# A change to a kernel

A Trainium2 kernel in raw Bass. Each change is traced through the code before it is run; then its result is given, and at the end why.

## The inputs

From the reference program:

~~~python
kernel_name = 'mk_conv_seq_d2_conv_nchw128_r4_8f1e76'
~~~

The reference program's inputs, by name, type and shape:

~~~text
x: float32 [8, 32, 32, 32]
L0_conv_ln1_g: float32 [32]
L0_conv_ln1_b: float32 [32]
L0_conv_scale: float32 [1]
L0_conv_q1: float32 [32, 32, 1, 1]
L0_conv_q3: float32 [32, 32, 3, 3]
L0_conv_k1: float32 [32, 32, 1, 1]
L0_conv_k3: float32 [32, 32, 3, 3]
L0_conv_v1: float32 [32, 32, 1, 1]
L0_conv_v3: float32 [32, 32, 3, 3]
L0_conv_o_w: float32 [32, 32, 1, 1]
L0_conv_ln2_g: float32 [32]
L0_conv_ln2_b: float32 [32]
L0_conv_g1: float32 [64, 32, 1, 1]
L0_conv_g3: float32 [64, 64, 3, 3]
L0_conv_i1: float32 [64, 32, 1, 1]
L0_conv_i3: float32 [64, 64, 3, 3]
L0_conv_r1: float32 [32, 64, 1, 1]
L1_conv_conv1_w: float32 [32, 32, 3, 3]
L1_conv_conv1_b: float32 [32]
L1_conv_conv2_w: float32 [32, 32, 3, 3]
L1_conv_conv2_b: float32 [32]
L1_conv_mask_w: float32 [32, 32, 3, 3]
L1_conv_mask_b: float32 [32]
L1_conv_q_w: float32 [32, 32, 1, 1]
L1_conv_q_b: float32 [32]
L1_conv_k_w: float32 [32, 32, 1, 1]
L1_conv_k_b: float32 [32]
L1_conv_v_w: float32 [32, 32, 1, 1]
L1_conv_v_b: float32 [32]
~~~

## The kernel

This version passes the check below. Parts that the changes do not touch are left out, as marked.

~~~python
from contextlib import ExitStack
import concourse.bass as bass
from concourse import mybir
F32 = mybir.dt.float32
BF16 = mybir.dt.bfloat16
ALU = mybir.AluOpType
ACT = mybir.ActivationFunctionType
AX = mybir.AxisListType
P = 128
B, C, H, W = 8, 32, 32, 32
PAIRS = B // 2
R = P // C
RH = H // R
BLK = RH * W
PW = W + 2
PLANE = (H + 2) * W
D = 4
EC = 64
# ... lines 19 to 21 left out
TH, TW = 4, 8
KH, KW = TH + 2, TW + 2
KEYS = KH * KW
TA, TB = RH // TH, W // TW
UNITS = 2 * TA * TB
UPB = UNITS // 2
KSLOT = 64
GI_BANKS = (1, 3, 2, 0)
K_EQ, K_HEAD, K_SELJ, K_AVG, K_ID, K_WIN = 0, 32, 160, 164, 292, 420
K_END = K_WIN + UPB * KEYS
V_BC1, V_BC2, V_BM, V_BQ, V_BK, V_BV, V_SCALE, V_LN, V_OW = 0, 1, 2, 3, 4, 5, 6, 7, 7 + 4 * W
V_END = V_OW + D * C
class Signal:
    def __init__(self, sem, per_pair, start):
        self.sem, self.per_pair, self.start = sem, per_pair, start
# ... lines 37 to 41 left out
    def done(self, pair):
        return self.at(pair, self.per_pair)
def build(nc, x, shape_consts, vectors, w1_qkv, w3_qkv, w1_gi, w3_gi, conv_w, l1_qkv, r1_t, out):
    with ExitStack() as ctx:
        def sb(name, shape, dt=F32):
            return ctx.enter_context(nc.sbuf_tensor(name, shape, dt))
        def sem(name):
            return ctx.enter_context(nc.semaphore(name))
# ... lines 50 to 53 left out
        ps = ctx.enter_context(nc.psum_tensor("ps", [P, 8, BANK], F32))
        kc = sb("kc", [P, K_END])
        vec = sb("vec", [P, V_END])
        w1a = sb("w1a", [C, 3 * C])
        w3a = sb("w3a", [C, 3, 3, 3 * C])
        w1b = sb("w1b", [EC, 2 * C])
        w3b = sb("w3b", [EC, 3, 2, 3 * EC])
        w_conv = sb("w_conv", [P, 3, 3, C])
        w_qk = sb("w_qk", [P, 3, 2, 2, C])
        w_v = sb("w_v", [P, 3, C])
        w_gi = sb("w_gi", [3 * C, 3, 2, EC])
        w_bd = sb("w_bd", [P, 3, P])
        w_r1 = sb("w_r1", [P, 2, C])
        ident_bf = sb("ident_bf", [P, P], BF16)
        win_bf = sb("win_bf", [P, UPB * KEYS], BF16)
        inv_scale = sb("inv_scale", [P, 1])
        half_bm = sb("half_bm", [P, 1])
# ... lines 71 to 73 left out
        x_res = sb("x_res", [P, 2, BLK])
# ... lines 75 to 80 left out
        sh_ln1 = sb("sh_ln1", [P, 2, PLANE])
        sh_ln2 = sb("sh_ln2", [3 * C, 2, PLANE])
        sh_x2 = sb("sh_x2", [P, 2, PLANE])
        sh_in = sb("sh_in", [P, 2, PLANE])
# ... lines 85 to 88 left out
        sc_m = sb("sc_m", [P, 2 * D, C])
        sc_d = sb("sc_d", [P, 2 * D])
        sm = sb("sm", [P, 4, 2 * D])
        mix_p = sb("mix_p", [P, 2, D, C])
        mix_s = sb("mix_s", [P, 2, C])
        mix = sb("mix", [P, 2, R, C])
        gate = sb("gate", [P, 4, BANK])
        gi = sb("gi", [P, 2, BANK])
        hn = sb("hn", [P, 2, BLK])
        hc = sb("hc", [P, 2, BLK])
        st6 = sb("st6", [P, 2, 6])
        st = sb("st", [P, 2, 2])
        sts = sb("sts", [P, 8, 2])
        th = sb("th", [P, 2 * BLK])
        msk = sb("msk", [P, 2 * BLK])
        omm = sb("omm", [P, 2 * BLK])
        xm = sb("xm", [P, 2, RH + 2, PW])
        q_bd = sb("q_bd", [P, UNITS, R, TH * TW])
        k_h = sb("k_h", [P, 2, RH + 2, PW])
        xw = sb("xw", [P, UNITS, KEYS])
        v_t = sb("v_t", [P, UNITS // 2, P])
        prob = sb("prob", [P, UNITS, KSLOT])
        table_in = sb("table_in", [P, 1])
        wsm = sb("wsm", [P, 3, UNITS])
        p_t = sb("p_t", [P, UNITS // 2 * R, 2, TH * TW])
# ... lines 114 to 122 stand in the diff
        g_sq = [signal("ln1_squares", 1), signal("ln2_squares", 1)]
        g_rs = [signal("ln1_rstd", 1), signal("ln2_rstd", 1)]
        planes_by = {n: {e: signal(f"{n}_planes_{e}", 16 * R if e == "dma" else 1, start=1)
                         for e in (("dma",) if n == "ln1" else ()) + ("dve", "act")}
                     for n in ("ln1", "ln2", "x2", "in")}
        g_qkt = signal("qkt_in_psum", 2)
        g_qkt_sb = signal("qkt_in_sbuf", 2)
        g_v4 = signal("v4_in_psum", 1, start=1)
        g_v4_sb = signal("v4_in_sbuf", 1)
        g_gram = signal("gram_in_psum", 1, start=1)
        g_score = signal("score_steps", 11)
        g_rep = signal("scores_by_head", 1)
        g_pexp = signal("head_exp", 1)
        g_y = signal("attn_out_in_psum", 1, start=1)
        g_x1 = signal("x1_done", 1)
        g_i = signal("gate_info_in_psum", 4, start=1)
        g_gelu = signal("gelu_done", 4)
        g_gi = signal("gated", 4, start=1)
        g_r1 = signal("r1_in_psum", 1, start=1)
        g_x2 = signal("x2_done", 1, start=1)
        g_xw = signal("key_windows", 2 * TA)
        g_c1 = signal("conv1_in_psum", 1, start=1)
        g_c1_sb = signal("conv1_in_sbuf", 1)
        g_in = signal("inorm_steps", 6)
        g_avg = signal("inorm_averages", 2, start=1)
# ... lines 148 to 162 left out
        g_sm = signal("window_softmax_steps", 5)
        g_we = signal("window_exp", 1)
        g_t = signal("probs_t_in_psum", 2, start=1)
        g_t_sb = signal("probs_t_in_sbuf", 4, start=1)
        g_pv = signal("window_out_in_psum", 1, start=1)
        g_o1 = signal("out1_in_sbuf", 1)
        g_res = signal("residual_steps", 2, start=1)
        g_fin = signal("final_steps", 3, start=1)
        g_out = signal("out_stored", 16 * R, start=1)
        block = ctx.enter_context(nc.Block())
        x_dram = x.rearrange("b c (r q) w -> r c b (q w)", r=R)
        out_dram = out.rearrange("b c (r q) w -> r c b (q w)", r=R)
        def alone(engine):
            engine.wait_ge(s_zero, Z_PADS)
        def is_first(pair):
            return isinstance(pair, int) and pair == 0
        def flat(t):
            return t.rearrange("p i m -> p (i m)")
        def plane(t):
            return t[:, :, :].rearrange("p i (y x) -> p i y x", x=W)
        def shift_copies(copy, src, planes, s, row_blocks):
            cut_left, cut_right = max(1 - s, 0), max(s - 1, 0)
            n = W - cut_left - cut_right
            for r in row_blocks:
                ins = copy(plane(planes)[C * s:C * s + C, :, 1 + RH * r:1 + RH * r + RH, cut_left:cut_left + n],
# ... lines 188 to 194 stand in the diff
                for r in range(R):
# ... lines 196 to 211 stand in the diff
                for r in range(R):
                    start = (1 + RH * r) * W
                    sp.dma_start(sh_ln1[C:2 * C, :, start:start + BLK], ln1_out[C * r:C * r + C])\
                      .then_inc(planes_by["ln1"]["dma"].sem, 16)
            def store(pair):
                alone(sp)
                sp.wait_ge(g_fin.sem, g_fin.done(pair))
                for r in range(R):
                    sp.dma_start(out_dram[r][:, bass.ts(pair, 2), :], out_s[C * r:C * r + C, :, :])\
                      .then_inc(g_out.sem, 16)
            def load_norm(pair):
                alone(sp)
# ... lines 224 to 231 stand in the diff
                    load_norm(pair + 3)
                if front:
                    load_res(pair + 2)
# ... lines 235 to 241 stand in the diff
            load_norm(2)
            ln1_planes(2)
            with sp.Fori(0, PAIRS - 3) as pair:
                step(pair, True, True)
            step(PAIRS - 3, True, False)
            step(PAIRS - 2, False, False)
            last = PAIRS - 1
            store(last)
# ... lines 250 to 260 stand in the diff
                nc.gpsimd.tensor_tensor(ln_s[n][:, 3, :], ln_s[n][:, 2, :], neg_half[:, :], ALU.pow)\
                  .then_inc(rs.sem, 1)
            def inorm_rstd(pair):
                pool.wait_ge(g_in.sem, g_in.at(pair, 6))
                nc.gpsimd.tensor_tensor(sts[:, 6, :], sts[:, 4, :], neg_half[:, 0:2], ALU.pow)\
                  .then_inc(g_inr.sem, 1)
            def residual(pair):
                pool.wait_ge(g_xm.sem, g_xm.at(pair, 1))
                pool.wait_ge(g_fin.sem, g_fin.before(pair))
                nc.gpsimd.tensor_tensor(omm[:, :], ones[:, :], msk[:, :], ALU.subtract)\
                  .then_inc(g_res.sem, 1)
                pool.wait_ge(g_o1.sem, g_o1.done(pair))
                pool.wait_ge(g_x2.sem, g_x2.done(pair))
                nc.gpsimd.tensor_tensor(res[:, :], out1[:, :], flat(x2[:, :, :]), ALU.add)\
                  .then_inc(g_res.sem, 1)
            def step(pair, front, norm):
                rstd(1, pair + 1)
                inorm_rstd(pair)
# ... lines 279 to 285 stand in the diff
            with pool.Fori(0, PAIRS - 3) as pair:
                step(pair, True, True)
            step(PAIRS - 3, True, False)
            step(PAIRS - 2, False, False)
            last = PAIRS - 1
            inorm_rstd(last)
# ... lines 292 to 297 stand in the diff
            for r in range(R):
                act.dma_start(w_bd[C * r:C * r + C, :, C * r:C * r + C], l1_qkv).then_inc(s_diag, 16)
            for h in range(2):
                act.dma_start(w_r1[EC * h:EC * h + EC, h, :], r1_t).then_inc(s_diag, 16)
            def squares(n, pair):
                g, sq = g_ln[n], g_sq[n]
                act.wait_ge(g.sem, g.at(pair, 2))
                nc.scalar.activation(ln_q[n][:, :, :], ln_c[n][:, :, :], ACT.Square).then_inc(sq.sem, 1)
            def act_copy(o, i):
                return nc.scalar.activation(o, i, ACT.Copy)
            def planes(name, src, dst, src_ready, reader, pair):
                act.wait_ge(src_ready.sem, src_ready.done(pair))
                act.wait_ge(reader.sem, reader.before(pair))
                if name != "ln1":
                    shift_copies(act_copy, src, dst, 1, (R - 1,))
                shift_copies(act_copy, src, dst, 2, range(R)).then_inc(planes_by[name]["act"].sem, 1)
            def qk_t_evac(pair, i):
                act.wait_ge(g_qkt.sem, g_qkt.at(pair, i + 1))
                act.wait_ge(g_gram.sem, g_gram.before(pair))
                nc.scalar.activation(qk_t[:, i, :], ps[:, i, :], ACT.Copy).then_inc(g_qkt_sb.sem, 1)
            def v4_evac(pair):
                act.wait_ge(g_v4.sem, g_v4.done(pair))
                act.wait_ge(g_y.sem, g_y.before(pair))
                nc.scalar.activation(v4[:, :, :].rearrange("p i m -> p (i m)"), ps[:, 2, :], ACT.Copy)\
                  .then_inc(g_v4_sb.sem, 1)
            def load_exp_table():
                nc.scalar.activation(table_in[:, :], vec[:, V_SCALE:V_SCALE + 1], ACT.Exp)
# ... lines 325 to 327 left out
            def gelu(pair, n):
                act.wait_ge(g_i.sem, g_i.at(pair, n + 1))
                act.wait_ge(g_gi.sem, g_gi.before(pair))
                nc.scalar.activation(gate[EC:P, n, :], ps[0:EC, GI_BANKS[n], :], ACT.Gelu).then_inc(g_gelu.sem, 1)
            def conv1_evac(pair):
                act.wait_ge(g_c1.sem, g_c1.done(pair))
                act.wait_ge(g_act.sem, g_act.before(pair))
                nc.scalar.activation(hc[:, :, :].rearrange("p i m -> p (i m)"), ps[:, 4, :], ACT.Identity,
                                     bias=vec[:, V_BC1:V_BC1 + 1]).then_inc(g_c1_sb.sem, 1)
            def tanh_mask(pair):
# ... lines 338 to 340 left out
                nc.scalar.activation(th[:, :], ps[:, 6, :], ACT.Tanh, bias=half_bm[:, 0:1], scale=0.5)\
                  .then_inc(g_th.sem, 1)
            def out1_evac(pair):
# ... lines 344 to 346 left out
                nc.scalar.activation(out1[:, :], ps[:, 7, :], ACT.Identity, bias=vec[:, V_BC2:V_BC2 + 1])\
                  .then_inc(g_o1.sem, 1)
            def q_evac(pair):
                act.wait_ge(g_q.sem, g_q.done(pair))
                act.wait_ge(g_s.sem, g_s.before(pair))
                for r in range(R // 2):
                    rows = slice(C * r, C * r + C)
                    nc.scalar.activation(q_bd[rows, :, r, :],
                                         ps[rows, 4, :].rearrange("p (u m) -> p u m", u=UNITS), ACT.Identity,
                                         bias=vec[rows, V_BQ:V_BQ + 1]).then_inc(g_q_sb.sem, 1)
            def k_evac(pair):
                act.wait_ge(g_k.sem, g_k.done(pair))
                for i in range(2):
                    nc.scalar.activation(k_h[:, i, :, :].rearrange("p y x -> p (y x)"),
                                         ps[:, 5 + i, 0:(RH + 2) * PW], ACT.Identity,
                                         bias=vec[:, V_BK:V_BK + 1]).then_inc(g_k_sb.sem, 1)
            def key_windows(pair):
                act.wait_ge(g_halo.sem, g_halo.done(pair))
                act.wait_ge(g_v.sem, g_v.before(pair))
                for ia in range(2 * TA):
                    i, a = ia // TA, ia % TA
                    for b in range(TB):
                        ins = nc.scalar.activation(
                            xw[:, TB * ia + b, :].rearrange("p (y x) -> p y x", x=KW),
                            xm[:, i, TH * a:TH * a + KH, TW * b:TW * b + KW], ACT.Copy)
                    ins.then_inc(g_xw.sem, 1)
            def window_exp(pair):
                act.wait_ge(g_sm.sem, g_sm.at(pair, 2))
                nc.scalar.activation(prob[:, :, 0:KEYS], prob[:, :, 0:KEYS], ACT.Exp).then_inc(g_we.sem, 1)
            def probs_t(pair):
                act.wait_ge(g_pv.sem, g_pv.before(pair))
                for t in range(2):
                    act.wait_ge(g_t.sem, g_t.at(pair, t + 1))
                    for h in range(2):
                        rows = slice(KSLOT * h, KSLOT * h + KSLOT)
# ... lines 382 to 389 stand in the diff
                planes("ln2", ln2_out, sh_ln2, g_ln[1], g_i, pair)
            def x2_planes(pair):
                planes("x2", x2, sh_x2, g_x2, g_c1, pair)
            def in_planes(pair):
                planes("in", act_in, sh_in, g_lr, g_c2, pair)
            def step(pair, front, norm):
                load_exp_table()
                squares(1, pair + 1)
                if front:
                    qk_t_evac(pair + 2, 0)
                conv1_evac(pair)
                if front:
                    qk_t_evac(pair + 2, 1)
                    head_exp(pair + 2)
                    v4_evac(pair + 2)
                in_planes(pair)
                ln2_planes(pair + 1)
                tanh_mask(pair)
                q_evac(pair)
                k_evac(pair)
                out1_evac(pair)
                key_windows(pair)
                if norm:
                    squares(0, pair + 3)
                window_exp(pair)
                gelu(pair + 1, 0)
                gelu(pair + 1, 1)
                probs_t(pair)
                gelu(pair + 1, 2)
                gelu(pair + 1, 3)
                if norm:
# ... lines 421 to 426 stand in the diff
            qk_t_evac(0, 1)
            v4_evac(0)
            head_exp(0)
            ln1_planes(1)
            squares(1, 0)
# ... lines 432 to 446 stand in the diff
            step(PAIRS - 2, False, False)
            last = PAIRS - 1
            conv1_evac(last)
            in_planes(last)
            tanh_mask(last)
            out1_evac(last)
            q_evac(last)
            k_evac(last)
            key_windows(last)
            window_exp(last)
# ... lines 457 to 483 stand in the diff
                return vec[:, V_LN + W * k:V_LN + W * k + W].unsqueeze(1).broadcast_to([P, 2 * RH, W])
            def ln_center(n, src, pair):
                g = g_ln[n]
                x3 = src.rearrange("p i (y x) -> p (i y) x", x=W)
                nc.vector.reduce_sum(ln_s[n][:, 0, :], x3, AX.X).then_inc(g.sem, 1)
                dve.wait_ge(g.sem, g.at(pair, 1))
                nc.vector.scalar_tensor_tensor(out=ln_c[n][:, :, :], in0=ln_per_row(n, 0), scalar=1.0 / W, in1=x3,
                                               op0=ALU.mult, op1=ALU.subtract).then_inc(g.sem, 1)
                dve.wait_ge(g.sem, g.at(pair, 2))
                nc.vector.tensor_tensor(ln_d[n][:, :, :], ln_c[n][:, :, :], ln_per_col(2 * n), ALU.mult).then_inc(g.sem, 1)
            def ln_var(n, pair):
                g, sq = g_ln[n], g_sq[n]
                dve.wait_ge(sq.sem, sq.done(pair))
                nc.vector.reduce_sum(ln_s[n][:, 1, :], ln_q[n][:, :, :], AX.X).then_inc(g.sem, 1)
                dve.wait_ge(g.sem, g.at(pair, 4))
                nc.vector.tensor_scalar(ln_s[n][:, 2, :], ln_s[n][:, 1, :], 1.0 / W, EPS, ALU.mult, ALU.add)\
                  .then_inc(g.sem, 1)
            def ln_apply(n, dst, name, pair):
                g, rs = g_ln[n], g_rs[n]
                dve.wait_ge(rs.sem, rs.done(pair))
                nc.vector.tensor_tensor(ln_d[n][:, :, :], ln_d[n][:, :, :], ln_per_row(n, 3), ALU.mult).then_inc(g.sem, 1)
                dve.wait_ge(g.sem, g.at(pair, 6))
                planes_read(name, pair)
                nc.vector.tensor_tensor(dst[:, :, :].rearrange("p i (y x) -> p (i y) x", x=W),
                                        ln_per_col(2 * n + 1), ln_d[n][:, :, :], ALU.subtract).then_inc(g.sem, 1)
# ... lines 509 to 512 left out
            def planes(name, src, dst, src_ready, reader, pair):
                dve.wait_ge(src_ready.sem, src_ready.done(pair))
                dve.wait_ge(reader.sem, reader.before(pair))
                if name == "ln1":
                    shift_copies(nc.vector.tensor_copy, src, dst, 3, range(R))
                else:
                    shift_copies(nc.vector.tensor_copy, src, dst, 1, range(R - 1))
                shift_copies(nc.vector.tensor_copy, src, dst, 0, range(R)).then_inc(planes_by[name]["dve"].sem, 1)
            def ln1_center(pair):
                dve.wait_ge(g_xn.sem, g_xn.done(pair))
                ln_center(0, x_norm[:, :, :], pair)
            def ln1_apply(pair):
                ln_apply(0, ln1_out, "ln1", pair)
                planes("ln1", ln1_out, sh_ln1, g_ln[0], g_v4, pair)
# ... lines 527 to 529 left out
            def head_scores(pair):
                g = g_score
                dve.wait_ge(g_gram.sem, g_gram.done(pair))
                eq = kc[:, K_EQ:K_EQ + C].unsqueeze(1).broadcast_to([P, 2 * D, C])
                nc.vector.tensor_tensor(sc_m[:, :, :], ps[:, 3, 0:2 * P].rearrange("p (e c) -> p e c", c=C),
                                        eq, ALU.mult).then_inc(g.sem, 1)
                dve.wait_ge(g.sem, g.at(pair, 1))
                nc.vector.reduce_sum(sc_d[:, :], sc_m[:, :, :], AX.X).then_inc(g.sem, 1)
            def head_max(pair):
                g = g_score
                dve.wait_ge(g_rep.sem, g_rep.done(pair))
                nc.vector.tensor_scalar(sm[:, 0, :], ps[:, 3, 2 * P:2 * P + 2 * D], inv_scale[:, 0:1], None,
                                        ALU.mult).then_inc(g.sem, 1)
# ... lines 543 to 546 left out
            def head_mix(pair):
# ... lines 548 to 551 left out
                nc.vector.reciprocal(sm[:, 3, 4:6], sm[:, 3, 2:4]).then_inc(g.sem, 1)
                dve.wait_ge(g.sem, g.at(pair, 7))
                nc.vector.tensor_tensor(sm3[0], sm3[2], per_image(4), ALU.mult).then_inc(g.sem, 1)
                dve.wait_ge(g.sem, g.at(pair, 8))
                for i in range(2):
                    p_b = sm[:, 0, D * i:D * i + D].unsqueeze(2).broadcast_to([P, D, C])
                    ow = vec[:, V_OW:V_OW + D * C].rearrange("p (e o) -> p e o", o=C)
                    mul = nc.vector.tensor_tensor(mix_p[:, i, :, :], ow, p_b, ALU.mult)
# ... lines 560 to 564 left out
                sel = kc[:, K_SELJ:K_SELJ + R].unsqueeze(2).broadcast_to([P, R, C])
                for i in range(2):
                    mul = nc.vector.tensor_tensor(mix[:, i, :, :], sel,
                                                  mix_s[:, i, :].unsqueeze(1).broadcast_to([P, R, C]), ALU.mult)
                mul.then_inc(g.sem, 1)
            def ln2_center(pair):
                dve.wait_ge(g_y.sem, g_y.done(pair))
                dve.wait_ge(g_x.sem, g_x.done(pair))
                nc.vector.tensor_tensor(flat(x1[:, :, :]), ps[:, 3, :], flat(x_res[:, :, :]), ALU.add)\
                  .then_inc(g_x1.sem, 1)
                dve.wait_ge(g_x1.sem, g_x1.done(pair))
                ln_center(1, x1[:, :, :], pair)
            def ln2_apply(pair):
                ln_apply(1, ln2_out, "ln2", pair)
                planes("ln2", ln2_out, sh_ln2, g_ln[1], g_i, pair)
            def gated(pair, n):
                dve.wait_ge(g_gelu.sem, g_gelu.at(pair, n + 1))
                dve.wait_ge(g_r1.sem, g_r1.before(pair))
                nc.vector.tensor_tensor(gi[EC * (n % 2):EC * (n % 2) + EC, n // 2, :], ps[EC:P, GI_BANKS[n], :],
                                        gate[EC:P, n, :], ALU.mult).then_inc(g_gi.sem, 1)
# ... lines 585 to 603 left out
            def inorm_mean(pair):
# ... lines 605 to 610 left out
                for i in range(2):
                    ins = nc.vector.scalar_tensor_tensor(
                        out=sts[:, 2, i:i + 1], in0=sts[:, 1, i:i + 1], scalar=sts[:, 1, i:i + 1],
                        in1=st[:, i, 1:2], op0=ALU.mult, op1=ALU.add)
                ins.then_inc(g.sem, 1)
            def inorm_var(pair):
# ... lines 617 to 621 left out
                for i in range(2):
                    ins = nc.vector.tensor_scalar(hn[:, i, :], hc[:, i, :], sts[:, 0, i:i + 1], sts[:, 6, i:i + 1],
                                                  ALU.subtract, ALU.mult)
                ins.then_inc(g_act.sem, 1)
            def lrelu(pair):
# ... lines 627 to 630 left out
                nc.vector.scalar_tensor_tensor(out=flat(act_in[:, :, :]), in0=flat(hn[:, :, :]), scalar=SLOPE,
                                               in1=flat(hn[:, :, :]), op0=ALU.mult, op1=ALU.max)\
                  .then_inc(g_lr.sem, 1)
            def masked(pair):
                dve.wait_ge(g_th.sem, g_th.done(pair))
                nc.vector.tensor_scalar(msk[:, :], th[:, :], 0.5, 0.5, ALU.mult, ALU.add).then_inc(g_xm.sem, 1)
                dve.wait_ge(g_xm.sem, g_xm.at(pair, 1))
                dve.wait_ge(g_v.sem, g_v.before(pair))
                nc.vector.tensor_tensor(xm[:, :, 1:1 + RH, 1:1 + W],
                                        msk[:, :].rearrange("p (i y x) -> p i y x", i=2, x=W),
                                        act_in[:, :, :].rearrange("p i (y x) -> p i y x", x=W), ALU.mult).then_inc(g_xm.sem, 1)
                dve.wait_ge(g_xm.sem, g_xm.at(pair, 2))
                for r in range(R - 1):
                    nc.vector.tensor_copy(xm[C * r + C:C * r + 2 * C, :, 0, :], xm[C * r:C * r + C, :, RH, :])
                    ins = nc.vector.tensor_copy(xm[C * r:C * r + C, :, RH + 1, :],
                                                xm[C * r + C:C * r + 2 * C, :, 1, :])
                ins.then_inc(g_halo.sem, 1)
            def q_evac(pair):
                dve.wait_ge(g_q.sem, g_q.done(pair))
                dve.wait_ge(g_s.sem, g_s.before(pair))
                for r in range(R // 2, R):
                    rows = slice(C * r, C * r + C)
                    nc.vector.tensor_scalar(q_bd[rows, :, r, :],
                                            ps[rows, 4, :].rearrange("p (u m) -> p u m", u=UNITS),
                                            vec[rows, V_BQ:V_BQ + 1], None, ALU.add).then_inc(g_q_sb.sem, 1)
# ... lines 656 to 661 left out
            def window_softmax(pair):
                g = g_sm
                sims = ps[:, 5:7, 0:UPB * KEYS].rearrange("p b (u k) -> p b u k", k=KEYS)
                pr4 = prob[:, :, 0:KEYS].rearrange("p (b u) k -> p b u k", b=2)
# ... lines 666 to 673 left out
            def window_probs(pair):
                g = g_sm
                dve.wait_ge(g_we.sem, g_we.done(pair))
                nc.vector.reduce_sum(wsm[:, 1, :], prob[:, :, 0:KEYS], AX.X).then_inc(g.sem, 1)
                dve.wait_ge(g.sem, g.at(pair, 3))
                nc.vector.reciprocal(wsm[:, 2, :], wsm[:, 1, :]).then_inc(g.sem, 1)
                dve.wait_ge(g.sem, g.at(pair, 4))
                nc.vector.tensor_tensor(prob[:, :, 0:KEYS], prob[:, :, 0:KEYS], wsm[:, 2, :].unsqueeze(2)
                                        .broadcast_to([P, UNITS, KEYS]), ALU.mult)\
                  .then_inc(g.sem, 1)
            def final(pair):
# ... lines 685 to 687 left out
                nc.vector.scalar_tensor_tensor(out=dif[:, :], in0=ps[:, 5, :], scalar=vec[:, V_BV:V_BV + 1],
# ... lines 689 to 691 left out
                nc.vector.tensor_tensor(dif[:, :], dif[:, :], omm[:, :], ALU.mult).then_inc(g.sem, 1)
# ... lines 693 to 695 left out
            def x2_all(pair):
                x2_sum(pair)
                planes("x2", x2, sh_x2, g_x2, g_c1, pair)
            def lrelu_all(pair):
                lrelu(pair)
                planes("in", act_in, sh_in, g_lr, g_c2, pair)
            def step(pair, front, norm):
                ln2_center(pair + 1)
                ln_var(1, pair + 1)
                inorm(pair)
                inorm_mean(pair)
                if front:
                    head_scores(pair + 2)
                inorm_var(pair)
                if front:
                    head_max(pair + 2)
                lrelu_all(pair)
                ln2_apply(pair + 1)
                if front:
                    head_mix(pair + 2)
                masked(pair)
                q_evac(pair)
                if norm:
                    ln1_center(pair + 3)
                    ln_var(0, pair + 3)
                window_softmax(pair)
                v_evac(pair)
                if norm:
                    ln1_apply(pair + 3)
                window_probs(pair)
                gated(pair + 1, 0)
                gated(pair + 1, 1)
                gated(pair + 1, 2)
                gated(pair + 1, 3)
                x2_all(pair + 1)
# ... lines 731 to 757 stand in the diff
            step(PAIRS - 2, False, False)
            last = PAIRS - 1
            inorm(last)
            inorm_mean(last)
            inorm_var(last)
            lrelu_all(last)
            masked(last)
            q_evac(last)
            window_softmax(last)
            v_evac(last)
            window_probs(last)
            final(last)
# ... lines 770 to 776 stand in the diff
                        at, q = 3 * C * (2 * d + m), C * (s + d)
                        nc.tensor.matmul(ps[q:q + C, 0, at:at + 3 * C], w1a[:, C * m:C * m + C],
                                         w3a[:, s, m, :], start=True, stop=True)
            for s in range(3):
                mm = nc.tensor.matmul(ps[C * s:C * s + C, 2, 0:3 * C], w1a[:, 2 * C:3 * C], w3a[:, s, 2, :],
                                      start=True, stop=True)
            mm.then_inc(s_fold, 1)
            for m in range(2):
                for s in range(3):
# ... lines 786 to 794 stand in the diff
                        mm = nc.tensor.matmul(ps[C * r:C * r + C, bank, :], weight(dy),
                                              plane(planes)[:, :, RH * r + dy:RH * r + dy + RH, 0:W],
                                              start=(dy == 0), stop=(dy == 2))
                return mm
            def planes_ready(name, pair):
                for g in planes_by[name].values():
                    pe.wait_ge(g.sem, g.done(pair))
            def qk(pair, i):
                planes_ready("ln1", pair)
                if i == 1 and not is_first(pair):
                    pe.wait_ge(g_x2.sem, g_x2.before(pair - 1))
                for h in range(2):
                    for d in range(0, D, 2):
                        to = ps[:, i, 2 * P * h:2 * P * h + 2 * P]\
                            .rearrange("p (m d c) -> p d m c", m=2, d=D)[:, d:d + 2, :, :]
                        for dy in range(3):
                            at = W * (H // 2 * h + dy) + d
                            mm = nc.tensor.matmul(to, sh_ln1[:, i, at:at + D * P - D + 1:D],
                                                  w_qk[:, dy, :, :, :].rearrange("p d m c -> p (d m c)"),
                                                  start=(dy == 0), stop=(dy == 2), skip_group_check=True)
                mm.then_inc(g_qkt.sem, 1)
            def v_by_head(pair):
                xs = plane(sh_ln1)
                for dy in range(3):
                    for d in range(D):
                        mm = nc.tensor.matmul(ps[C * d:C * d + C, 2, :], w_v[:, dy, :],
# ... lines 821 to 823 left out
            def gram(pair):
                if not is_first(pair):
                    pe.wait_ge(g_x1.sem, g_x1.done(pair - 1))
# ... lines 827 to 833 left out
            def by_head(pair):
                pe.wait_ge(g_score.sem, g_score.at(pair, 2))
                nc.tensor.matmul(ps[:, 3, 2 * P:2 * P + 2 * D], kc[:, K_HEAD:K_HEAD + P], sc_d[:, :],
# ... lines 837 to 849 left out
            def gate_info(pair, i):
                xs = plane(sh_ln2)
                planes_ready("ln2", pair)
                pe.wait_ge(g_x1.sem, g_x1.done(pair))
                for h in range(2):
                    for dy in range(3):
                        y = H // 2 * h + dy
                        mm = nc.tensor.matmul(ps[:, GI_BANKS[2 * i + h], :],
                                              w_gi[:, dy, :, :].rearrange("p m o -> p (m o)"),
                                              xs[:, i, y:y + H // 2, 0:W], start=(dy == 0), stop=(dy == 2))
                    mm.then_inc(g_i.sem, 1)
            def reduce_1(pair):
                pe.wait_ge(g_gi.sem, g_gi.done(pair))
                for r in range(R):
                    mm = nc.tensor.matmul(ps[C * r:C * r + C, 1, :], w_r1[:, r // 2, :],
                                          gi[:, :, BLK * (r % 2):BLK * (r % 2) + BLK], start=True, stop=True)
                mm.then_inc(g_r1.sem, 1)
            def conv1(pair):
                planes_ready("x2", pair)
                pe.wait_ge(g_t_sb.sem, g_t_sb.before(pair))
                block_conv(sh_x2, 4, lambda dy: w_conv[:, 0, dy, :]).then_inc(g_c1.sem, 1)
            def average_mean(pair):
                avg = kc[:, K_AVG:K_AVG + P]
# ... lines 873 to 875 left out
            def average_var(pair):
                avg = kc[:, K_AVG:K_AVG + P]
                pe.wait_ge(g_in.sem, g_in.at(pair, 5))
                nc.tensor.matmul(ps[:, 5, 2:4], avg, sts[:, 2, :], start=True, stop=True).then_inc(g_avg.sem, 1)
            def mask_conv(pair):
                planes_ready("in", pair)
                block_conv(sh_in, 6, lambda dy: w_conv[:, 2, dy, :]).then_inc(g_mk.sem, 1)
            def conv2(pair):
                block_conv(sh_in, 7, lambda dy: w_conv[:, 1, dy, :]).then_inc(g_c2.sem, 1)
            def window_q(pair):
                pe.wait_ge(g_xm.sem, g_xm.done(pair))
                for ia in range(2 * TA):
                    i, a = ia // TA, ia % TA
                    rhs = xm[:, i, 1 + TH * a:1 + TH * a + TH, 1:1 + W]\
                        .rearrange("p y (b x) -> p b y x", x=TW)
                    mm = nc.tensor.matmul(ps[:, 4, P * ia:P * ia + P], w_bd[:, 0, :], rhs, start=True, stop=True)
                mm.then_inc(g_q.sem, 1)
            def window_k(pair):
# ... lines 894 to 896 left out
                for i in range(2):
                    mm = nc.tensor.matmul(ps[:, 5 + i, 0:(RH + 2) * PW], w_bd[:, 1, :],
                                          xm[:, i, :, :].rearrange("p y x -> p (y x)"), start=True, stop=True)
                mm.then_inc(g_k.sem, 1)
            def window_v(pair):
# ... lines 902 to 904 left out
                for u in range(UNITS):
                    half, t = u % 2, u // 2
                    mm = nc.tensor.matmul(ps[KSLOT * half:KSLOT * half + KEYS, (7, 4)[t // 4],
                                             P * (t % 4):P * (t % 4) + P],
                                          xw[:, u, :], w_bd[:, 2, :], start=True, stop=True)
                mm.then_inc(g_v.sem, 1)
            def window_scores(pair):
                pe.wait_ge(g_q_sb.sem, g_q_sb.done(pair))
                pe.wait_ge(g_k_sb.sem, g_k_sb.done(pair))
                for bank in range(2):
                    nc.tensor.matmul(ps[:, 5 + bank, 0:UPB * KEYS], ident_bf[:, :], win_bf[:, :],
                                     start=True, stop=False, skip_group_check=True)
                for r in range(0, R, 2):
                    rows = slice(C * r, C * r + 2 * C)
                    for u in range(UNITS):
                        i, a, b = u // (TA * TB), u // TB % TA, u % TB
                        at = KEYS * (u % UPB)
                        mm = nc.tensor.matmul(ps[rows, 5 + u // UPB, at:at + KEYS],
                                              q_bd[:, u, r:r + 2, :].rearrange("p r m -> p (r m)"),
# ... lines 924 to 926 left out
            def probs_transposed(pair):
                pe.wait_ge(g_sm.sem, g_sm.done(pair))
                pe.wait_ge(g_v_sb.sem, g_v_sb.done(pair))
                for t in range(UNITS // 2):
                    mm = nc.tensor.transpose(ps[:, (7, 4)[t // 4], P * (t % 4):P * (t % 4) + P],
                                             prob[:, 2 * t:2 * t + 2, :].rearrange("p u k -> p (u k)"),
                                             kc[:, K_ID:K_ID + P])
                    if t % 4 == 3:
                        mm.then_inc(g_t.sem, 1)
            def window_out(pair):
                alone(pe)
                pe.wait_ge(g_t_sb.sem, g_t_sb.done(pair))
                for r in range(R):
                    o = ps[C * r:C * r + C, 5, :].rearrange("p (i a y b x) -> p i a b y x", i=2, a=TA, b=TB, x=TW)
                    for t in range(UNITS // 2):
                        i, a, b = t // (TA * TB // 2), t // (TB // 2) % TA, 2 * (t % (TB // 2))
                        mm = nc.tensor.matmul(o[:, i, a, b:b + 2, :, :], v_t[:, t, C * r:C * r + C],
                                              p_t[:, R * t + r, :, :].rearrange("p h m -> p (h m)"),
                                              start=True, stop=True)
                mm.then_inc(g_pv.sem, 1)
            def step(pair, front, norm):
                attn_out(pair + 1)
                if front:
                    qk(pair + 2, 0)
                conv1(pair)
                if front:
                    qk(pair + 2, 1)
                average_mean(pair)
                if front:
                    gram(pair + 2)
                average_var(pair)
                if front:
                    by_head(pair + 2)
                    v_by_head(pair + 2)
                mask_conv(pair)
                conv2(pair)
                if front:
                    front_read(pair + 2)
                window_q(pair)
                window_k(pair)
                window_scores(pair)
                window_v(pair)
                gate_info(pair + 1, 0)
                probs_transposed(pair)
# ... lines 971 to 980 stand in the diff
            qk(1, 1)
            v_by_head(1)
# ... lines 983 to 991 stand in the diff
            step(PAIRS - 2, False, False)
            last = PAIRS - 1
            conv1(last)
            average_mean(last)
            average_var(last)
            mask_conv(last)
            conv2(last)
            window_q(last)
            window_k(last)
            window_scores(last)
            window_v(last)
            probs_transposed(last)
            window_out(last)
def shape_constants():
    import numpy as np
    p = np.arange(P)
    c = np.zeros((P, K_END), np.float32)
    c[:, K_EQ:K_EQ + C] = p[:, None] % C == np.arange(C)
    c[:, K_HEAD:K_HEAD + P] = (p[:, None] // C == p // C) & (p[:, None] % C // D == p % C // D)
    c[:, K_SELJ:K_SELJ + R] = p[:, None] % D == np.arange(R)
    c[:, K_AVG:K_AVG + P] = (p[:, None] % C == p % C) / R
    c[:, K_ID:K_ID + P] = np.eye(P)
    y, x = p[:, None] % (TH * TW) // TW, p[:, None] % TW
    ky, kx = np.arange(KEYS) // KW, np.arange(KEYS) % KW
    near = (ky >= y) & (ky <= y + 2) & (kx >= x) & (kx <= x + 2)
    c[:, K_WIN:K_END] = np.tile(np.where(near, 0.0, -1e30), (1, UPB))
    return c
def kernel(**inputs):
# ... lines 1020 to 1025 left out
    def by_partition(v):
        return np.tile(v.reshape(C, 1), (R, 1))
# ... lines 1028 to 1032 left out
    o_rows = np.tile(np.repeat(o_rows.reshape(C // D, D * C), D, axis=0), (R, 1))
    arrays = {
        "x": a["x"],
        "shape_consts": shape_constants(),
        "vectors": np.concatenate(
# ... lines 1038 to 1040 left out
        "w1_qkv": np.concatenate([L0[k].reshape(C, C) for k in ("q1", "k1", "v1")], axis=1),
        "w3_qkv": np.stack([taps(L0[k]) for k in ("q3", "k3", "v3")], axis=2)
                    .transpose(1, 0, 2, 3, 4).reshape(C, 3, 3, 3 * C),
        "w1_gi": np.concatenate([L0[k].reshape(EC, C) for k in ("g1", "i1")], axis=1),
        "w3_gi": np.stack([taps(L0[k]) for k in ("g3", "i3")], axis=2)
                   .transpose(1, 0, 2, 3, 4).reshape(EC, 3, 2, 3 * EC),
        "conv_w": np.stack([taps(L1[k]).reshape(3 * C, 3, C) for k in ("conv1_w", "conv2_w", "mask_w")], axis=1),
        "l1_qkv": np.stack([L1[k].reshape(C, C).T for k in ("q_w", "k_w", "v_w")], axis=1),
        "r1_t": L0["r1"].reshape(C, EC).T,
# ... lines 1050 to 1059 left out
~~~

## The check

Each version is built for the chip and then run in the instruction-level simulator with its race detector on. The run must end, and the outputs must be finite and agree with the reference within bounds. A version can fail by a data race, a semaphore race, a deadlock, NaN or inf, wrong values, a read of memory that it has not written, or a refusal by the build. The simulator fills memory that was never written with NaN and refuses most reads of bytes that still belong to an earlier tile.

## Change 1, to the kernel above

~~~diff
--- before.py
+++ after.py
@@ -114,9 +114,10 @@
         out1 = sb("out1", [P, 2 * BLK])
         res = sb("res", [P, 2 * BLK])
         dif = sb("dif", [P, 2 * BLK])
-        s_consts, s_w, s_diag = sem("s_consts"), sem("s_w"), sem("s_diag")
-        s_zero, s_zero_bd = sem("s_zero"), sem("s_zero_bd")
-        s_fold, s_wready = sem("s_fold"), sem("s_wready")
+        s_consts, s_vec = sem("shape_consts_loaded"), sem("vectors_loaded")
+        s_w, s_diag = sem("fold_weights_loaded"), sem("other_weights_loaded")
+        s_zero, s_zero_bd, s_late = sem("planes_cleared"), sem("weights_cleared"), sem("window_buffers_cleared")
+        s_fold, s_wready = sem("folds_in_psum"), sem("constants_prepared")
         g_xn = signal("x_for_norm_loaded", 16 * R)
         g_x = signal("x_for_sum_loaded", 16 * R)
         g_ln = [signal("ln1_steps", 7), signal("ln2_steps", 7)]
@@ -188,7 +189,8 @@
                            src[C * r:C * r + C, :, :].rearrange("p i (y x) -> p i y x", x=W)
                            [:, :, :, cut_right:cut_right + n])
             return ins
-        Z_PADS = 7
+        Z_LN1, Z_LN2, Z_X2, Z_IN, Z_PADS = 3, 4, 5, 6, 7
+        W_QKV, W_ALL = 3, 8
         @block.sync
         def _(sp):
             def load(dst, loaded, pair):
@@ -196,16 +198,12 @@
                     sp.dma_start(dst[C * r:C * r + C, :, :],
                                  x_dram[r][:, bass.ts(pair, 2), :]).then_inc(loaded.sem, 16)
             load(x_norm, g_xn, 0)
-            sp.dma_start(vec[:, :], vectors).then_inc(s_consts, 16)
-            sp.dma_start(w1a[:, :], w1_qkv).then_inc(s_w, 16)
-            sp.dma_start(w3a[:, :, :, :], w3_qkv).then_inc(s_w, 16)
+            sp.dma_start(vec[:, :], vectors).then_inc(s_vec, 16)
             sp.dma_start(w1b[:, :], w1_gi).then_inc(s_w, 16)
             sp.dma_start(w3b[:, :, :, :], w3_gi).then_inc(s_w, 16)
             for g in signals:
                 if g.start:
                     sp.sem_inc(g.sem, g.start)
-            sp.wait_ge(s_zero, Z_PADS)
-            load(x_res, g_x, 0)
             def ln1_planes(pair):
                 sp.wait_ge(g_v4.sem, g_v4.before(pair))
                 sp.wait_ge(g_ln[0].sem, g_ln[0].done(pair))
@@ -224,8 +222,9 @@
                 sp.wait_ge(g_ln[0].sem, g_ln[0].at(pair - 1, 2))
                 load(x_norm, g_xn, pair)
             def load_res(pair):
-                alone(sp)
-                sp.wait_ge(g_x1.sem, g_x1.done(pair - 1))
+                if not is_first(pair):
+                    alone(sp)
+                    sp.wait_ge(g_x1.sem, g_x1.done(pair - 1))
                 load(x_res, g_x, pair)
             def step(pair, front, norm):
                 if norm:
@@ -235,7 +234,9 @@
                 if norm:
                     ln1_planes(pair + 3)
                 store(pair)
+            sp.wait_ge(s_zero, Z_LN1)
             ln1_planes(0)
+            load_res(0)
             load_norm(1)
             ln1_planes(1)
             load_res(1)
@@ -250,11 +251,10 @@
             sp.wait_ge(g_out.sem, g_out.done(last))
         @block.gpsimd
         def _(pool):
-            for t in (sh_ln1, sh_ln2, sh_x2, sh_in, xm):
-                nc.gpsimd.memset(t[:], 0.0).then_inc(s_zero, 1)
             nc.gpsimd.memset(neg_half[:, :], -0.5).then_inc(s_zero, 1)
             nc.gpsimd.memset(ones[:, :], 1.0).then_inc(s_zero, 1)
-            pool.wait_ge(s_zero, Z_PADS)
+            def clear(t):
+                nc.gpsimd.memset(t[:], 0.0).then_inc(s_zero, 1)
             def rstd(n, pair):
                 g, rs = g_ln[n], g_rs[n]
                 pool.wait_ge(g.sem, g.at(pair, 5))
@@ -279,7 +279,13 @@
                 residual(pair)
                 if norm:
                     rstd(0, pair + 3)
+            clear(sh_ln1)
+            pool.wait_ge(s_zero, 1)
             rstd(0, 0)
+            clear(sh_ln2)
+            clear(sh_x2)
+            clear(sh_in)
+            clear(xm)
             rstd(0, 1)
             rstd(1, 0)
             rstd(0, 2)
@@ -292,6 +298,8 @@
             residual(last)
         @block.scalar
         def _(act):
+            act.dma_start(w1a[:, :], w1_qkv).then_inc(s_w, 16)
+            act.dma_start(w3a[:, :, :, :], w3_qkv).then_inc(s_w, 16)
             act.dma_start(kc[:, :], shape_consts).then_inc(s_consts, 16)
             act.wait_ge(s_zero_bd, 3)
             act.dma_start(w_conv[0:3 * C, :, :, :], conv_w).then_inc(s_diag, 16)
@@ -382,8 +390,7 @@
                         nc.scalar.activation(p_t[rows, 4 * R * t:4 * R * t + 4 * R, h, :],
                                              ps[rows, (7, 4)[t], :].rearrange("p (q m) -> p q m", m=TH * TW),
                                              ACT.Copy).then_inc(g_t_sb.sem, 1)
-            act.wait_ge(s_consts, 32)
-            act.wait_ge(s_wready, 8)
+            act.wait_ge(s_vec, 16)
             def ln1_planes(pair):
                 planes("ln1", ln1_out, sh_ln1, g_ln[0], g_v4, pair)
             def ln2_planes(pair):
@@ -421,6 +428,7 @@
                     ln1_planes(pair + 3)
                 x2_planes(pair + 1)
             squares(0, 0)
+            act.wait_ge(s_zero, Z_LN1)
             ln1_planes(0)
             squares(0, 1)
             qk_t_evac(0, 0)
@@ -432,15 +440,18 @@
             qk_t_evac(1, 0)
             qk_t_evac(1, 1)
             v4_evac(1)
+            act.wait_ge(s_zero, Z_PADS)
             ln2_planes(0)
             head_exp(1)
+            squares(0, 2)
             gelu(0, 0)
             gelu(0, 1)
-            squares(0, 2)
             gelu(0, 2)
             gelu(0, 3)
+            ln1_planes(2)
             x2_planes(0)
-            ln1_planes(2)
+            act.wait_ge(s_wready, W_ALL)
+            act.wait_ge(s_late, 5)
             with act.Fori(0, PAIRS - 3) as pair:
                 step(pair, True, True)
             step(PAIRS - 3, True, False)
@@ -457,27 +468,31 @@
             probs_t(last)
         @block.vector
         def _(dve):
-            for t in (w_bd, w_r1, w_conv):
+            for t in (w_bd, w_r1, w_conv, ps[:, 0, 0:12 * C], ps[:, 2, 0:3 * C]):
                 nc.vector.memset(t[:], 0.0).then_inc(s_zero_bd, 1)
-            for t in (ps, q_bd, prob, p_t):
-                nc.vector.memset(t[:], 0.0).then_inc(s_zero_bd, 1)
-            dve.wait_ge(s_consts, 32)
-            nc.vector.tensor_copy(ident_bf[:, :], kc[:, K_ID:K_ID + P]).then_inc(s_wready, 1)
-            nc.vector.tensor_copy(win_bf[:, :], kc[:, K_WIN:K_END]).then_inc(s_wready, 1)
-            nc.vector.reciprocal(inv_scale[:, :], vec[:, V_SCALE:V_SCALE + 1]).then_inc(s_wready, 1)
-            nc.vector.tensor_scalar(half_bm[:, :], vec[:, V_BM:V_BM + 1], 0.5, None, ALU.mult)\
-              .then_inc(s_wready, 1)
-            dve.wait_ge(s_fold, 2)
-            qk_f = ps[:, 0, 0:12 * C].rearrange("p (d m y o) -> p d m y o", d=2, m=2, o=C)
-            for d in range(2):
-                nc.vector.tensor_copy(w_qk[:, :, d, :, :].rearrange("p y m o -> p m y o"), qk_f[:, d])\
+            dve.wait_ge(s_vec, 16)
+            def folded_qkv():
+                dve.wait_ge(s_fold, 1)
+                qk_f = ps[:, 0, 0:12 * C].rearrange("p (d m y o) -> p d m y o", d=2, m=2, o=C)
+                for d in range(2):
+                    nc.vector.tensor_copy(w_qk[:, :, d, :, :].rearrange("p y m o -> p m y o"), qk_f[:, d])\
+                      .then_inc(s_wready, 1)
+                nc.vector.tensor_copy(w_v[:, :, :], ps[:, 2, 0:3 * C].rearrange("p (y o) -> p y o", o=C))\
                   .then_inc(s_wready, 1)
-            nc.vector.tensor_copy(w_v[:, :, :], ps[:, 2, 0:3 * C].rearrange("p (y o) -> p y o", o=C))\
-              .then_inc(s_wready, 1)
-            gi_f = ps[0:3 * C, 1, 0:6 * EC].rearrange("p (m y o) -> p m y o", m=2, o=EC)
-            nc.vector.tensor_copy(w_gi[:, :, :, :].rearrange("p y m o -> p m y o"), gi_f).then_inc(s_wready, 1)
-            dve.wait_ge(s_wready, 8)
-            dve.wait_ge(s_zero, Z_PADS)
+            def other_constants():
+                dve.wait_ge(s_fold, 2)
+                gi_f = ps[0:3 * C, 1, 0:6 * EC].rearrange("p (m y o) -> p m y o", m=2, o=EC)
+                nc.vector.tensor_copy(w_gi[:, :, :, :].rearrange("p y m o -> p m y o"), gi_f).then_inc(s_wready, 1)
+                nc.vector.reciprocal(inv_scale[:, :], vec[:, V_SCALE:V_SCALE + 1]).then_inc(s_wready, 1)
+                nc.vector.tensor_scalar(half_bm[:, :], vec[:, V_BM:V_BM + 1], 0.5, None, ALU.mult)\
+                  .then_inc(s_wready, 1)
+                dve.wait_ge(s_consts, 16)
+                nc.vector.tensor_copy(ident_bf[:, :], kc[:, K_ID:K_ID + P]).then_inc(s_wready, 1)
+                nc.vector.tensor_copy(win_bf[:, :], kc[:, K_WIN:K_END]).then_inc(s_wready, 1)
+                dve.wait_ge(s_wready, W_ALL)
+            def clear_window_buffers():
+                for t in (q_bd, prob, p_t, ps[:, 4, :], ps[:, 7, :]):
+                    nc.vector.memset(t[:], 0.0).then_inc(s_late, 1)
             def ln_per_row(n, k):
                 return ln_s[n][:, k, :].unsqueeze(2).broadcast_to([P, 2 * RH, W])
             def ln_per_col(k):
@@ -731,27 +746,32 @@
                 final(pair)
             ln1_center(0)
             ln_var(0, 0)
+            folded_qkv()
+            dve.wait_ge(s_zero, Z_LN1)
             ln1_apply(0)
+            other_constants()
             ln1_center(1)
             ln_var(0, 1)
+            clear_window_buffers()
             head_scores(0)
             head_max(0)
             head_mix(0)
             ln1_apply(1)
             ln2_center(0)
             ln_var(1, 0)
+            dve.wait_ge(s_zero, Z_PADS)
             ln2_apply(0)
             head_scores(1)
             head_max(1)
             head_mix(1)
+            ln1_center(2)
+            ln_var(0, 2)
             gated(0, 0)
             gated(0, 1)
-            ln1_center(2)
-            ln_var(0, 2)
+            ln1_apply(2)
             gated(0, 2)
             gated(0, 3)
             x2_all(0)
-            ln1_apply(2)
             with dve.Fori(0, PAIRS - 3) as pair:
                 step(pair, True, True)
             step(PAIRS - 3, True, False)
@@ -770,7 +790,7 @@
         @block.tensor
         def _(pe):
             pe.wait_ge(s_w, 64)
-            pe.wait_ge(s_zero_bd, 4)
+            pe.wait_ge(s_zero_bd, 5)
             for d in range(2):
                 for m in range(2):
                     for s in range(3):
@@ -786,9 +806,6 @@
                     mm = nc.tensor.matmul(ps[C * s:C * s + C, 1, 3 * EC * m:3 * EC * m + 3 * EC],
                                           w1b[:, C * m:C * m + C], w3b[:, s, m, :], start=True, stop=True)
             mm.then_inc(s_fold, 1)
-            pe.wait_ge(s_wready, 8)
-            pe.wait_ge(s_diag, 16 * (1 + R + 2))
-            pe.wait_ge(s_consts, 32)
             def block_conv(planes, bank, weight):
                 for dy in range(3):
                     for r in range(R):
@@ -971,10 +988,14 @@
                 gate_info(pair + 1, 1)
                 window_out(pair)
                 reduce_1(pair + 1)
+            pe.wait_ge(s_wready, W_QKV)
             qk(0, 0)
+            pe.wait_ge(s_fold, 2)
+            pe.wait_ge(s_wready, W_QKV+1)
             qk(0, 1)
             v_by_head(0)
             gram(0)
+            pe.wait_ge(s_consts, 16)
             by_head(0)
             attn_out(0)
             qk(1, 0)
@@ -983,9 +1004,12 @@
             gram(1)
             by_head(1)
             front_read(1)
+            pe.wait_ge(s_wready, W_ALL)
+            pe.wait_ge(s_diag, 16 * (1 + R + 2))
             gate_info(0, 0)
             gate_info(0, 1)
             reduce_1(0)
+            pe.wait_ge(s_late, 5)
             with pe.Fori(0, PAIRS - 3) as pair:
                 step(pair, True, True)
             step(PAIRS - 3, True, False)
~~~

### Trace

1. The hunks, in order.
- Semaphores are renamed, and `s_vec` and `s_late` are new.
- `Z_LN1..Z_PADS = 3,4,5,6,7`, `W_QKV, W_ALL = 3, 8`.
- SP: `vec` goes to `s_vec`, `w1a`/`w3a` leave for ACT, and the `Z_PADS` wait and early `x_res` load go. `load_res` skips its waits for pair 0. A `Z_LN1` wait precedes `ln1_planes(0)`, then `load_res(0)`.
- Pool: `neg_half`, `ones`, `sh_ln1`, a wait for 1, `rstd(0,0)`, then four clears.
- ACT: two weight loads, `s_vec` for `s_consts`/`s_wready`, later waits for `Z_LN1`, `Z_PADS`, `W_ALL`, `s_late`; `squares(0,2)` and `ln1_planes(2)` move.
- DVE: the full `ps` memset becomes parts of banks 0 and 2; constants split into `folded_qkv` and `other_constants`; `q_bd`, `prob`, `p_t`, banks 4 and 7 are cleared later; pair 2's norm moves.
- PE: `s_zero_bd` 5; the one large wait is split over the prologue.

2. Semaphore totals. `s_w` gets 16 × 4 = 64, two from SP and two from ACT, and PE waits 64, the full total, so arrival order is irrelevant. `s_vec` and `s_consts` each have one DMA and a wait of 16. `s_zero_bd` gets 5 from DVE: ACT's wait of 3 covers `w_bd, w_r1, w_conv` in that order, PE's wait of 5 covers both PSUM memsets. `s_wready`: 2 + 1 in `folded_qkv`, then 1 + 2 + 2, making 8. `s_late` gets 5. `s_diag` stays 7 × 16 = 112. Every wait is reachable.

3. Does `s_zero` name the right memset? Order on Pool: `neg_half` 1, `ones` 2, `sh_ln1` 3, `sh_ln2` 4, `sh_x2` 5, `sh_in` 6, `xm` 7. `pool.wait_ge(s_zero, 1)` guards `neg_half` for `rstd(0,0)`. The Trainium skill's GPSIMD page says the Q7 cores are not ordered between consecutive instructions but that completion needs all eight; the queue is strict FIFO and one engine makes all increments, so value 1 is `neg_half`.

4. Who guards `ones`? Pool now waits only for 1, and `residual` reads `ones[:, :]`. It first does `pool.wait_ge(g_xm.sem, ...)`; `masked` on DVE raised that after DVE passed `dve.wait_ge(s_zero, Z_PADS)`, so 7 was seen. The chain orders the memset before the read.

5. Are padded planes written before clearing? `sh_ln1` has three writers. SP waits `Z_LN1` before `ln1_planes(0)`, ACT before its `ln1_planes(0)`, DVE before `ln1_apply(0)`. PE reads the pads only after `planes_ready("ln1", 0)`, which inherits these waits. `sh_ln2`, `sh_x2`, `sh_in` and `xm` are first touched after `Z_PADS` on ACT (before `ln2_planes(0)`) and on DVE (before `ln2_apply(0)`). All writers are ordered.

6. Do PSUM holes replace the former zeros?
- Bank 0 folds go to `q = C*(s+d)`, columns `96*(2d+m)` to at most 384. For d=0 partitions 96–127 stay unwritten, for d=1 partitions 0–31; `qk_f` reads all 128. The memset `ps[:, 0, 0:12*C]` covers 384 columns.
- Bank 2 folds cover partitions 0–95, columns 0–95; `ps[:, 2, 0:3*C]` is zeroed on all 128.
- Bank 1 is read only at `ps[0:96, 1, 0:384]`; s=0..2 and m=0,1 with 192 columns each fill it.

Each fold uses `start=True`. No hole survives here.

7. Banks 3, 5, 6, 4, 7. `window_k` writes 340 columns and `k_evac` reads 340. The `ident_bf` matmul writes 8 × 60 = 480 columns with `start=True` before the accumulating ones, and 480 are read. Mask conv and conv2 fill banks 6 and 7, conv1 and `window_q` fill bank 4. `window_v` leaves partitions 60–63 and 124–127 alone, but those hold earlier finite data, and `prob` columns 60–63 stay zero. Part of `gram` and `attn_out` in bank 3 is left out; `head_scores` reads 256 columns, two 128-column products by shape, and nothing printed shows a hole.

8. Do DVE and PE collide on a bank? `s_fold` 1 comes with the last bank 2 fold; the skill's TensorE page says matmuls complete in program order, so bank 0 is done too. DVE then reads 0 and 2 while PE writes bank 1. `qk(0,0)` rewrites bank 0 after `s_wready` 3, so all three reads are over. `qk(0,1)` writes bank 1 after `W_QKV+1` = 4, and the fourth increment is the `w_gi` copy out of bank 1. `v_by_head(0)` writes bank 2, also after 3. Every rewrite trails its read.

9. Late clears: banks 4 and 7 are memset by DVE while PE's prologue uses banks 0–3 (`GI_BANKS` included). PE waits `s_late` 5 before its loop, ACT too. DVE's own `q_evac` and `window_softmax` follow PE results produced after that wait. Consumers of all five buffers sit behind 5.

10. Constants' first reads. `ln_center` and `ln_apply` read `vec` after DVE's `s_vec`; ACT's table load has its own. `head_scores` reads `kc` after `other_constants` waited `s_consts`; PE's `by_head(0)` follows `s_consts`. `inv_scale`, read by `head_max`, is covered by DVE's `W_ALL`; `half_bm` by ACT's. `w_gi`, `w_r1`, `w_conv`, `w_bd`, `ident_bf`, `win_bf` are used after PE's `W_ALL` and `s_diag`.

11. Can the reordering deadlock?
- First norm: DVE `ln_var(0,0)` needs ACT `squares(0,0)`, which needs only `s_vec` and DVE. Pool's `rstd(0,0)` follows, then clears to 7, which SP's `load_norm(1)` needs.
- `other_constants` needs `s_fold` 2 and DMA only.
- Pair 2: ACT `squares(0,2)` needs DVE `ln1_center(2)`, placed after `head_mix(1)`, which needs ACT's earlier `head_exp(1)`. `load_norm(2)` follows `load_res(1)`, which needs `g_x1` of pair 0, raised before.
- DVE `ln1_apply(2)` needs `rstd(0,2)`, and `g_v4.before(2)` from `v_by_head(1)`, before the gates on PE. `gated(0,1)` needs `gelu(0,1)`, earlier on ACT than `ln1_planes(2)`.
- `x2_planes(0)` comes after `ln1_planes(2)`, whose producer precedes `x2_all(0)` on DVE.

No circle closes; the per-signal order of increments is unchanged.

12. `load_res(0)` without waits: `x_res` has no earlier user, and `load_res(1)` waits `g_x1.done(0)`, raised after `g_x.done(0)`. SP's `sem_inc` starts still precede its plane DMAs, so start-valued waits are met as intended.

13. Forecast: no fault is found. The riskiest new access is PE's `qk(0,1)` into bank 1 while DVE is still preparing constants; `pe.wait_ge(s_wready, W_QKV+1)` closes it, because the `w_gi` copy is the fourth increment. The residual doubt is in omitted lines about bank 3. The version is expected to pass.

Verdict before the run: it passes the check (chance of passing: 87 in 100).

### Result

The version passed the check.

## Why change 1 passed

A near version deadlocked:

~~~text
DeadlockException: Deadlock detected!
simulate(): machine quiescent with 40 timeline(s) still parked — deadlock:
  core 0 I-101: parked on SemWait { wait: SyncWait { sync_type: semaphore, id: 104, ant_name: Some("planes_cleared"), wait_mode: sem_ge_imm, wait_value: Some(7), wait_reg: None }, receive_overhead_ns: 0 }
  core 0 I-1488: parked on SemWait { wait: SyncWait { sync_type: semaphore, id: 127, ant_name: Some("qkt_in_sbuf"), wait_mode: sem_ge_imm, wait_value: Some(1), wait_reg: None }, receive_overhead_ns: 29 }
[cut]
~~~

From that version to this one:

~~~diff
--- before.py
+++ after.py
@@ -284,8 +284,8 @@
             rstd(0, 0)
             clear(sh_ln2)
-            rstd(0, 1)
             clear(sh_x2)
             clear(sh_in)
             clear(xm)
+            rstd(0, 1)
             rstd(1, 0)
             rstd(0, 2)
~~~

One place that breaks is Pool's prologue. `clear(xm)`, the last of seven `s_zero` increments, must come before `rstd(0, 1)`. `rstd(0, 1)` waits for `g.at(pair, 5)` of pair 1. Those steps need `ln1_center(1)`, which needs `g_xn` of pair 1, loaded by SP's `load_norm(1)`. That call opens with `alone(sp)`, a wait for `Z_PADS`, 7. In this version `rstd(0, 0)` is followed by all four clears, so 7 arrives without pair 1.

The near version issues `rstd(0, 1)` after `clear(sh_ln2)`. Then `s_zero` holds 4 (`neg_half`, `ones`, `sh_ln1`, `sh_ln2`), the other three clears sit behind the wait, and the circle closes. The message shows it: I-101 parked on `planes_cleared` with wait value 7, SP's `load_norm(1)`, since the `Z_PADS` waits of ACT, DVE and PE come after work that pair 1 blocks.

I-1488, parked on `qkt_in_sbuf` at 1, is likely PE's `gram(0)`, a follow-on: ACT's `qk_t_evac(0, 0)` stands behind `squares(0, 1)`, which needs pair 1 too. The deciding rule comes from the code: a Pool wait holds the clears queued behind it, and SP needs them all.

The trace in hindsight. The forecast was right. Step 11 decided it: "then clears to 7, which SP's `load_norm(1)` needs" is the order the near version broke, though the trace did not test `rstd(0, 1)` by name and ranked bank 1 as the riskiest place.

Three slips that change nothing. Step 1: "the one large wait is split"; the diff removes three PE waits, on `s_wready`, `s_diag` and `s_consts`. Step 11: `other_constants` "needs `s_fold` 2 and DMA only"; it also waits `s_wready` for `W_ALL`, whose eight increments all come from DVE itself. Step 6: "Bank 1 is read only at `ps[0:96, 1, 0:384]`" holds for the folds alone; ACT's `qk_t_evac(0, 1)` later reads all of bank 1, after `qk(0, 1)` has written its 512 columns on 128 partitions.

Step 7 leaned on left-out lines for bank 3. The pass settles that doubt in the simulator; for the chip it is not run.

To carry over. When startup memsets on one queue are interleaved with compute that waits, check that no wait placed before the last counted memset depends, through a load or another engine, on that full count.
